# Token order of the routing rows, query blocks and combine selectors changed so that matmul weights are read contiguously

A Trainium2 kernel in raw Bass, reviewed for correctness before it was run.

## The reference

~~~python
import numpy as np
import jax
import jax.numpy as jnp
def _softmax(x, axis=-1):
    return jax.nn.softmax(x, axis=axis)
def _gelu(x):
    return jax.nn.gelu(x, approximate=True)
def _silu(x):
    return jax.nn.silu(x)
def _sigmoid(x):
    return jax.nn.sigmoid(x)
def _layernorm(x, axis=-1, eps=1e-05):
    m = jnp.mean(x, axis=axis, keepdims=True)
    v = jnp.var(x, axis=axis, keepdims=True)
    return (x - m) / jnp.sqrt(v + eps)
def _scatter_add(tgt, idx, src, axis=0):
    return tgt.at[idx].add(src)
def _segment_sum(src, seg, n):
    return jax.ops.segment_sum(src, seg, n)
kernel_name = 'mk_prb_d1_jaxref_r4_da2450'
def setup_inputs(seed: int=0):
    np.random.seed(seed)
    _w = jnp.asarray
    def _L0_attn_setup():
        import jax, jax.numpy as jnp
        import numpy as np
        EMBED_DIM = 256
        NUM_HEADS = 16
        HEAD_DIM = EMBED_DIM // NUM_HEADS
        def _sinusoid_pos_emb(seq_len, dim):
            pos = jnp.arange(seq_len, dtype=jnp.float32)
            idx = jnp.arange(dim // 2, dtype=jnp.float32)
            inv_freq = 1.0 / 10000.0 ** (2.0 * idx / dim)
            ang = pos[:, None] * inv_freq[None, :]
            return jnp.concatenate([jnp.sin(ang), jnp.cos(ang)], axis=-1)
        def _relative_shift(x):
            b, h, s, _ = x.shape
            x = jnp.pad(x, ((0, 0), (0, 0), (0, 0), (1, 0)))
            x = x.reshape(b, h, s + 1, s)
            return x[:, :, 1:, :].reshape(b, h, s, s)
        key = jax.random.key(seed)
        ks = jax.random.split(key, 12)
        D = EMBED_DIM
        sc = 1.0 / np.sqrt(D)
        inp = {'x': jax.random.normal(ks[0], (2, 512, D), dtype=jnp.float32)}
        for i, name in enumerate(['Wq', 'Wk', 'Wv', 'Wp', 'Wo']):
            inp[name] = jax.random.normal(ks[1 + i], (D, D), dtype=jnp.float32) * sc
            inp['b' + name[1].lower()] = jnp.zeros((D,), dtype=jnp.float32)
        inp['u'] = jax.random.normal(ks[6], (1, NUM_HEADS, 1, HEAD_DIM), dtype=jnp.float32) * 0.05
        inp['v'] = jax.random.normal(ks[7], (1, NUM_HEADS, 1, HEAD_DIM), dtype=jnp.float32) * 0.05
        return inp
    _L0_attn_in = _L0_attn_setup()
    def _L0_ffn_setup():
        import jax, jax.numpy as jnp
        import numpy as np
        N, T, D = (4, 1024, 256)
        NUM_EXPERTS = 8
        EXPERT_CAP = 2.0
        MLP_RATIO = 4
        HIDDEN = MLP_RATIO * D
        key = jax.random.key(seed)
        k1, k2, k3, k4 = jax.random.split(key, 4)
        x = jax.random.normal(k1, (N, T, D), dtype=jnp.float32)
        gate_w = jax.random.truncated_normal(k2, -2.0, 2.0, (D, NUM_EXPERTS), dtype=jnp.float32) * 0.02
        w1 = jax.random.normal(k3, (NUM_EXPERTS, D, HIDDEN), dtype=jnp.float32) * 0.02
        w2 = jax.random.normal(k4, (NUM_EXPERTS, HIDDEN, D), dtype=jnp.float32) * 0.02
        return {'x': x, 'gate_w': gate_w, 'w1': w1, 'w2': w2}
    _L0_ffn_in = _L0_ffn_setup()
    _d = {'L0_attn_x': _L0_attn_in['x'], 'L0_attn_Wq': _L0_attn_in['Wq'], 'L0_attn_bq': _L0_attn_in['bq'], 'L0_attn_Wk': _L0_attn_in['Wk'], 'L0_attn_bk': _L0_attn_in['bk'], 'L0_attn_Wv': _L0_attn_in['Wv'], 'L0_attn_bv': _L0_attn_in['bv'], 'L0_attn_Wp': _L0_attn_in['Wp'], 'L0_attn_bp': _L0_attn_in['bp'], 'L0_attn_Wo': _L0_attn_in['Wo'], 'L0_attn_bo': _L0_attn_in['bo'], 'L0_attn_u': _L0_attn_in['u'], 'L0_attn_v': _L0_attn_in['v'], 'L0_ffn_gate_w': _L0_ffn_in['gate_w'], 'L0_ffn_w1': _L0_ffn_in['w1'], 'L0_ffn_w2': _L0_ffn_in['w2']}
    _x0 = _d['L0_attn_x']
    _d['L0_attn_x'] = jax.random.normal(jax.random.fold_in(jax.random.key(seed), 1), (32, 512, 256), dtype=_x0.dtype)
    del _x0
    return _d
def reference(L0_attn_x, L0_attn_Wq, L0_attn_bq, L0_attn_Wk, L0_attn_bk, L0_attn_Wv, L0_attn_bv, L0_attn_Wp, L0_attn_bp, L0_attn_Wo, L0_attn_bo, L0_attn_u, L0_attn_v, L0_ffn_gate_w, L0_ffn_w1, L0_ffn_w2):
    def _L0_attn_ref(x, Wq, bq, Wk, bk, Wv, bv, Wp, bp, Wo, bo, u, v):
        import jax, jax.numpy as jnp
        import numpy as np
        EMBED_DIM = 256
        NUM_HEADS = 16
        HEAD_DIM = EMBED_DIM // NUM_HEADS
        def _sinusoid_pos_emb(seq_len, dim):
            pos = jnp.arange(seq_len, dtype=jnp.float32)
            idx = jnp.arange(dim // 2, dtype=jnp.float32)
            inv_freq = 1.0 / 10000.0 ** (2.0 * idx / dim)
            ang = pos[:, None] * inv_freq[None, :]
            return jnp.concatenate([jnp.sin(ang), jnp.cos(ang)], axis=-1)
        def _relative_shift(x):
            b, h, s, _ = x.shape
            x = jnp.pad(x, ((0, 0), (0, 0), (0, 0), (1, 0)))
            x = x.reshape(b, h, s + 1, s)
            return x[:, :, 1:, :].reshape(b, h, s, s)
        B, S, D = x.shape
        H, P = (NUM_HEADS, HEAD_DIM)
        def heads(t):
            return t.reshape(B, S, H, P).transpose(0, 2, 1, 3)
        q = heads(x @ Wq + bq)
        k = heads(x @ Wk + bk)
        val = heads(x @ Wv + bv)
        pos = _sinusoid_pos_emb(S, D) @ Wp + bp
        pos = pos.reshape(S, H, P).transpose(1, 0, 2)
        content_score = jnp.einsum('bhsp,bhtp->bhst', q + u, k)
        pos_score = jnp.einsum('bhsp,htp->bhst', q + v, pos)
        pos_score = _relative_shift(pos_score)
        score = (content_score + pos_score) / jnp.sqrt(jnp.float32(P))
        weights = jax.nn.softmax(score, axis=-1)
        out = jnp.einsum('bhst,bhtp->bhsp', weights, val)
        out = out.transpose(0, 2, 1, 3).reshape(B, S, D)
        return out @ Wo + bo
    def _L0_ffn_ref(x, gate_w, w1, w2):
        import jax, jax.numpy as jnp
        import numpy as np
        N, T, D = (4, 1024, 256)
        NUM_EXPERTS = 8
        EXPERT_CAP = 2.0
        MLP_RATIO = 4
        HIDDEN = MLP_RATIO * D
        x = x.astype(jnp.float32)
        n, t, d = x.shape
        k = int(EXPERT_CAP * t / NUM_EXPERTS)
        scores = jnp.einsum('ntd,de->nte', x, gate_w)
        probs = jax.nn.softmax(scores, axis=-1)
        probs = jnp.transpose(probs, (0, 2, 1))
        g, m = jax.lax.top_k(probs, k)
        xin = jax.vmap(lambda xb, mb: xb[mb])(x, m)
        h = jax.nn.gelu(jnp.einsum('nekd,edf->nekf', xin, w1))
        h = jnp.einsum('nekf,efd->nekd', h, w2)
        weighted = g[..., None] * h
        flat_idx = (m + jnp.arange(n, dtype=m.dtype)[:, None, None] * t).reshape(-1)
        out = jnp.zeros((n * t, d), dtype=jnp.float32).at[flat_idx].add(weighted.reshape(-1, d))
        out = out.reshape(n, t, d)
        return out.astype(jnp.bfloat16)
    x = L0_attn_x
    xn = _layernorm(x, axis=-1)
    x = x + _L0_attn_ref(xn, L0_attn_Wq, L0_attn_bq, L0_attn_Wk, L0_attn_bk, L0_attn_Wv, L0_attn_bv, L0_attn_Wp, L0_attn_bp, L0_attn_Wo, L0_attn_bo, L0_attn_u, L0_attn_v) + _L0_ffn_ref(xn, L0_ffn_gate_w, L0_ffn_w1, L0_ffn_w2)
    return x
_drawn_inputs = setup_inputs
def setup_inputs(seed=0):
    import zlib
    import numpy as np
    out = dict(_drawn_inputs(seed))
    spreads = {'L0_attn_bq': (0.0, 0.747),
     'L0_attn_bk': (0.0, 0.8),
     'L0_attn_bv': (0.0, 0.1),
     'L0_attn_bp': (0.0, 0.8),
     'L0_attn_bo': (0.0, 0.1)}
    factors = {'L0_attn_u': 8.0, 'L0_attn_v': 8.0}
    for name, (base, spread) in spreads.items():
        noise = np.random.default_rng([zlib.crc32(name.encode()), seed]).standard_normal(out[name].shape)
        drawn = base * np.exp(spread * noise) if base else spread * noise
        out[name] = jnp.asarray(drawn.astype(out[name].dtype))
    for name, factor in factors.items():
        out[name] = (out[name] * factor).astype(out[name].dtype)
    return out
~~~

## The kernel before

This version passed the check below.

Parts that the change does not touch are left out, as marked.

~~~python
from contextlib import ExitStack
import numpy as np
import concourse.bass as bass
from concourse import mybir
ALU = mybir.AluOpType
ACT = mybir.ActivationFunctionType
F32 = mybir.dt.float32
F32R = mybir.dt.float32r
BF16 = mybir.dt.bfloat16
AX_X = mybir.AxisListType.X
P = 128
D = 256
DC = D // P
B = 32
S = 512
TT = S // P
H = 16
HD = D // H
NQ = 4
QH = H // NQ
PH = 2
NP = H // PH
PR = PH * HD
COPIES = P // PR
NE = 8
F = 1024
FC = F // P
CAP = 2 * S // NE
HALF = B // 2
GB = 4
NG = B // GB
EPS = 1e-5
NEG = -3.0e38
SPLITS = ((0, 0), (0, 1), (1, 0))
# ... lines 35 to 51 left out
class Memory:
    def __init__(self, nc, ctx, phase):
        self.nc, self.ctx, self.phase = nc, ctx, phase
    def sb(self, name, shape, dt=F32):
        return self.ctx.enter_context(self.nc.sbuf_tensor(f"{self.phase}_{name}", shape, dt))
    def ps(self, name, shape):
        return self.ctx.enter_context(self.nc.psum_tensor(f"{self.phase}_{name}", shape, F32))
    def sem(self, name):
        return self.ctx.enter_context(self.nc.semaphore(f"{self.phase}_{name}"))
def shape_constants():
# ... lines 62 to 67 left out
    slots = np.tile(np.arange(CAP, dtype=np.float32), (P, 1))
# ... lines 69 to 75 left out
def norm_phase(nc, x, gate_w, ident_d, xn_d, xt_d, gate):
    with ExitStack() as ctx:
# ... lines 78 to 105 left out
        with nc.Block() as block:
            @block.sync
            def _(sp):
                sp.dma_start(ident[:, :], ident_d).then_inc(const_in, 16)
                sp.dma_start(gw[:, :, :], gate_w.rearrange("(c p) e -> p c e", p=P)).then_inc(const_in, 16)
                def body(i):
                    for s in range(2):
# ... lines 113 to 115 left out
                        wait_alone(sp, low, b + 1)
                        sp.dma_start(xt_d[bass.ds(b, 1)].rearrange("o p k c t -> p (o k) c t"), xts[:, s].bitcast(F32)).then_inc(stored[s], 16)
                first_apart(sp, B // 2, body)
                for s in range(2):
                    sp.wait_ge(stored[s], 32 * (B // 2))
            @block.gpsimd
            def _(pool):
# ... lines 123 to 129 left out
            def _(dve):
# ... lines 131 to 135 left out
                def low_part(b, s):
                    dve.wait_ge(high, b + 1)
                    dve.tensor_tensor(xts[:, s, 1], tp[:, s], xts[:, s, 0].bitcast(F32), ALU.subtract).then_inc(low, 1)
                def body(i):
                    for s in range(2):
# ... lines 141 to 151 left out
                        dve.wait_ge(recip, b + 1)
                        wait(dve, stored[s], i * 32)
                        wait(dve, turned, b - 1)
                        for t in range(TT):
                            ins = dve.tensor_scalar(xn[:, s, t], xin[:, s, t], mv[:, s, t, 0:1], rstd[:, s, t:t + 1],
# ... lines 157 to 161 left out
            def _(act):
                act.wait_ge(split, 1)
                def keep_scores(b, s):
                    act.wait_ge(scored, b + 1)
                    act.activation(gate[:, bass.ds(b, 1)], gp[:, s:s + 1, 0:TT * NE].rearrange("p o (t e) -> p o t e", e=NE),
                                   ACT.Copy).then_inc(kept, 1)
                def body(i):
                    for s in range(2):
                        b = i * 2 + s
                        act.wait_ge(aggr, (b + 1) * TT)
                        act.activation(sd[:, s], mv[:, s, :, 1], ACT.Sqrt, bias=eps[:, :]).then_inc(root, 1)
                        act.wait_ge(turned, b + 1)
                        wait(act, stored[s], i * 32)
                        act.activation(xts[:, s, 0], tp[:, s], ACT.Copy).then_inc(high, 1)
                        if not (isinstance(i, int) and i == 0):
                            keep_scores(b - 2, s)
# ... lines 178 to 181 left out
            def _(pe):
# ... lines 183 to 193 left out
                def body(i):
                    for s in range(2):
# ... lines 196 to 198 left out
                        for c in range(DC):
                            for t in range(TT):
                                ins = pe.transpose(tp[:, s, c, t * P:(t + 1) * P], xn[:, s, t, c * P:(c + 1) * P], ident[:, :])
                        ins.then_inc(turned, 1)
                        if not (isinstance(i, int) and b == 0):
                            scores(b - 1, 1 - s)
                first_apart(pe, B // 2, body)
                scores(B - 1, 1)
def route_phase(nc, ident_d, gate, slot_t, slot_d, prob_d):
    with ExitStack() as ctx:
        m = Memory(nc, ctx, "route")
        ident = m.sb("ident", [P, P])
        top = m.sb("top", [P, B * TT])
        den = m.sb("den", [P, B * TT])
        inv = m.sb("inv", [P, B * TT])
        probs = m.sb("probs", [P, B, TT, NE])
        by_tile = m.sb("by_tile", [P, TT, B, NE])
        rows = m.sb("rows", [P, 2, S])
        work = m.sb("work", [P, 2, S])
        best = m.sb("best", [P, 2, 8])
        mask = m.sb("mask", [P, 2, S])
        ones = m.sb("ones", [P, S])
        order = m.sb("order", [P, 2, S])
        slot = m.sb("slot", [P, 2, S])
        slot_b = m.sb("slot_b", [P, 2, S], BF16)
        tp = m.ps("tp", [P, 2, S])
        tb = m.ps("tb", [P, 2, S])
        const_in = m.sem("const_in")
        step = m.sem("step")
        exped = m.sem("exped")
        turned = m.sem("turned")
        row = m.sem("row")
        taken = [m.sem(f"taken{h}") for h in range(2)]
        slotted = m.sem("slotted")
        back = m.sem("back")
        stored = m.sem("stored")
        g3 = gate[:, :, :, :].rearrange("p b t e -> p (b t) e")
        p3 = probs[:, :, :, :].rearrange("p b t e -> p (b t) e")
        with nc.Block() as block:
            @block.sync
            def _(sp):
                sp.dma_start(ident[:, :], ident_d).then_inc(const_in, 16)
                wait_alone(sp, row, 2)
                sp.dma_start(prob_d.rearrange("(h r) t -> r h t", h=2), rows[:, :, :]).then_inc(stored, 16)
                wait_alone(sp, slotted, 2)
                sp.dma_start(slot_d.rearrange("(h r) t -> r h t", h=2), slot_b[:, :, :]).then_inc(stored, 16)
                wait_alone(sp, stored, 32)
            @block.vector
            def _(dve):
                dve.memset(ones[:, :], 1.0)
                dve.tensor_reduce(top[:, :], g3, AX_X, ALU.max).then_inc(step, 1)
                dve.wait_ge(step, 1)
                spread = top[:, :].unsqueeze(2).to_broadcast([P, B * TT, NE])
                dve.tensor_tensor(p3, g3, spread, ALU.subtract).then_inc(step, 1)
                dve.wait_ge(exped, 1)
                dve.tensor_reduce(den[:, :], p3, AX_X, ALU.add).then_inc(step, 1)
                dve.wait_ge(step, 3)
                dve.reciprocal(inv[:, :], den[:, :]).then_inc(step, 1)
                dve.wait_ge(step, 4)
                dve.tensor_tensor(by_tile[:, :, :, :].rearrange("p t b e -> p b t e"), probs[:, :, :, :],
                                  inv[:, :].rearrange("p (b t) -> p b t", t=TT).unsqueeze(3).to_broadcast([P, B, TT, NE]),
                                  ALU.mult).then_inc(step, 1)
                dve.wait_ge(turned, 1)
                for h in range(2):
                    dve.tensor_copy(rows[:, h], tp[:, h]).then_inc(row, 1)
                dve.wait_ge(row, 2)
                for k in range(CAP // 8):
                    for h in range(2):
                        src = rows if k == 0 else work
                        if k:
                            dve.wait_ge(taken[h], 2 * k)
                        dve.max(best[:, h], src[:, h]).then_inc(taken[h], 1)
                    for h in range(2):
                        src = rows if k == 0 else work
                        dve.wait_ge(taken[h], 2 * k + 1)
                        dve.match_replace(work[:, h], best[:, h], src[:, h], -1.0).then_inc(taken[h], 1)
                for h in range(2):
                    dve.wait_ge(taken[h], 2 * (CAP // 8))
                    dve.tensor_scalar(mask[:, h], work[:, h], 0.0, None, ALU.is_lt).then_inc(taken[h], 1)
                    dve.wait_ge(taken[h], 2 * (CAP // 8) + 1)
                    dve.tensor_tensor_scan(order[:, h], ones[:, :], mask[:, h], 0.0, ALU.mult, ALU.add).then_inc(taken[h], 1)
                    dve.wait_ge(taken[h], 2 * (CAP // 8) + 2)
                    dve.tensor_tensor(order[:, h], order[:, h], mask[:, h], ALU.mult).then_inc(taken[h], 1)
                    dve.wait_ge(taken[h], 2 * (CAP // 8) + 3)
                    dve.tensor_scalar(slot_b[:, h], order[:, h], -1.0, None, ALU.add)
                    dve.tensor_scalar(slot[:, h], order[:, h], -1.0, None, ALU.add).then_inc(slotted, 1)
                dve.wait_ge(back, 1)
                for h in range(2):
                    dve.tensor_copy(slot_t[:, h * HALF:(h + 1) * HALF].rearrange("p b t e -> p t b e"),
                                    tb[:, h].rearrange("p (t b e) -> p t b e", t=TT, e=NE))
            @block.scalar
            def _(act):
                act.wait_ge(step, 2)
                act.activation(p3, p3, ACT.Exp).then_inc(exped, 1)
            @block.tensor
            def _(pe):
                pe.wait_ge(const_in, 16)
                pe.wait_ge(step, 5)
                for h in range(2):
                    for t in range(TT):
                        ins = pe.transpose(tp[:, h, t * P:(t + 1) * P],
                                           by_tile[:, t, h * HALF:(h + 1) * HALF, :].rearrange("p b e -> p (b e)"), ident[:, :])
                ins.then_inc(turned, 1)
                pe.wait_ge(slotted, 2)
                for h in range(2):
                    for t in range(TT):
                        ins = pe.transpose(tb[:, h, t * P:(t + 1) * P], slot[:, h, t * P:(t + 1) * P], ident[:, :])
                ins.then_inc(back, 1)
def gather_phase(nc, slots_d, slot_t, xn_d, xin_d):
    with ExitStack() as ctx:
        m = Memory(nc, ctx, "gather")
        slots = m.sb("slots", [P, CAP])
        xn = m.sb("xn", [P, 2, TT, D])
# ... lines 312 to 329 left out
        with nc.Block() as block:
            @block.sync
            def _(sp):
                sp.dma_start(slots[:, :], slots_d).then_inc(const_in, 16)
                def body(i):
                    for s in range(2):
# ... lines 336 to 338 left out
                        for c in range(DC):
                            sp.dma_start(xin_d[:, bass.ds(b, 1), :, c].rearrange("e o p k -> p (o e) k"), out[:, s, c]).then_inc(stored[s], 16)
                first_apart(sp, B // 2, body)
                for s in range(2):
                    sp.wait_ge(stored[s], 32 * (B // 2))
            @block.gpsimd
            def _(pool):
# ... lines 346 to 352 left out
            def _(dve):
                dve.wait_ge(const_in, 16)
                def evacuate(b, s, turn):
                    wait(dve, stored[s], turn * 32)
                    for k in (0, 2):
                        dve.wait_ge(gathered, b * 4 + k + 1)
# ... lines 359 to 372 left out
            def _(act):
                def evacuate(b, s, turn):
                    wait(act, stored[s], turn * 32)
                    for k in (1, 3):
                        act.wait_ge(gathered, b * 4 + k + 1)
                        act.activation(out[:, s, k // 2, 4:8], gp[:, s, k].rearrange("p (e k) -> p e k", e=4),
                                       ACT.Copy).then_inc(out_b, 1)
                def body(i):
                    for s in range(2):
                        b = i * 2 + s
                        act.wait_ge(x_in[s], (i + 1) * 16)
                        wait(act, gathered, (b - 1) * 4)
                        act.activation(xs[:, s, 0], xn[:, s], ACT.Copy).then_inc(high, 1)
                        if not (isinstance(i, int) and b == 0):
                            evacuate(b - 1, 1 - s, i + s - 1)
# ... lines 388 to 407 left out
def attention_phase(nc, w, consts, xt_d, xs_d, att_d, sums_d):
    sin_d, ident_d, keep_d = consts
    LEAD = 5
    LAG = 2
    NX = 8
    NW = 2
    BH = 2 * H
    PAIRS = 2 * NP
    Q_AHEAD = 4
    K_AHEAD = 1
    ITERS = B // 2
    with ExitStack() as ctx:
        m = Memory(nc, ctx, "att")
        ident = m.sb("ident", [P, P])
        keep = m.sb("keep", [P, PH])
        bias_u = m.sb("bias_u", [P, NP])
        bias_v = m.sb("bias_v", [P, NP])
        bias_k = m.sb("bias_k", [P, NP])
        bias_p = m.sb("bias_p", [P, NP])
        raw = m.sb("raw", [P, 3, NP])
        bv = m.sb("bv", [P, D])
        wq = m.sb("wq", [P, 2, DC, NP, P], F32R)
        wk = m.sb("wk", [P, 2, DC, NP, P], F32R)
        wv = m.sb("wv", [P, 2, DC, D], F32R)
        pos = m.sb("pos", [P, NP, S], F32R)
        shifted = m.sb("shifted", [P, NX, TT, S])
        wst = shifted[:, 2].rearrange("p t s -> p (t s)").rearrange("p (k c n) -> p k c n", k=4, c=DC)
        wpd = shifted[:, 1].rearrange("p t s -> p (t s)").rearrange("p (c q n) -> p c q n", c=DC, q=NP)
        sinus = shifted[:, 0].rearrange("p t s -> p (t s)")[:, 0:DC * S].rearrange("p (c s) -> p c s", c=DC)
        xt = m.sb("xt", [P, 2, 2, DC, S], F32R)
        qd = m.sb("qd", [P, 2, 2, S], F32R)
        kd = m.sb("kd", [P, 2, S], F32R)
        qu = m.sb("qu", [P, 8, S], F32R)
        qv = m.sb("qv", [P, 4, S], F32R)
        val = m.sb("val", [P, 2, TT, H, HD + 1])
        xo = m.sb("xo", [P, NW, TT, S + 1])
        mn = m.sb("mn", [P, NX, TT])
        pt = m.sb("pt", [P, TT, S])
        osb = m.sb("osb", [P, 2, QH, P])
        xp = m.ps("xp", [P, 2, S])
        sp_ = m.ps("sp", [P, 2, S])
        tp = m.ps("tp", [P, 2, S])
        op = m.ps("op", [P, S])
        mp = m.ps("mp", [P, S])
        const_in = m.sem("const_in")
        set_up = m.sem("set_up")
        set_hi = m.sem("set_hi")
        p_full = m.sem("p_full")
        p_hi = m.sem("p_hi")
        p_lo = m.sem("p_lo")
        ones_set = m.sem("ones_set")
        edge_set = m.sem("edge_set")
# ... lines 460 to 498 left out
        with nc.Block() as block:
            @block.sync
            def _(sp):
                sp.dma_start(ident[:, :], ident_d).then_inc(const_in, 16)
                sp.dma_start(keep[:, :], keep_d).then_inc(const_in, 16)
                sp.dma_start(sinus, sin_d.rearrange("(c p) t -> p c t", p=P)).then_inc(const_in, 16)
                for k, name in enumerate(("Wq", "Wk", "Wv", "Wp")):
                    sp.dma_start(wst[:, k], w[name].rearrange("(c p) n -> p c n", p=P)).then_inc(const_in, 16)
                for copy in range(COPIES):
                    rows = slice(PR * copy, PR * (copy + 1))
                    for to, name in ((raw[rows, 0], "bq"), (raw[rows, 1], "u"), (raw[rows, 2], "v"),
                                     (bias_k[rows], "bk"), (bias_p[rows], "bp")):
                        sp.dma_start(to, columns(w[name]), allow_slow_non_contiguous=True).then_inc(const_in, 16)
                sp.dma_start(bv[:, :], w["bv"].partition_broadcast(P)).then_inc(const_in, 16)
                def load_xt(b, s):
# ... lines 514 to 524 left out
                def store_o(i, q):
# ... lines 526 to 528 left out
                    for t in range(TT):
                        sp.dma_start(dst[q % NQ, :, :, t * P:(t + 1) * P], osb[32 * t:32 * t + HD, q % 2]).then_inc(o_stored[q % 2], 16)
                    for t in range(TT):
                        row = 32 * t + HD
                        sp.dma_start(sums_d[at].rearrange("o (q h) t -> (o q) h t", q=NQ)[q % NQ:q % NQ + 1, :, t * P:(t + 1) * P],
                                     osb[row:row + 1, q % 2]).then_inc(o_stored[q % 2], 16)
                load_xt(0, 0)
                load_xt(1, 1)
                sp.wait_ge(p_lo, 2 * NP)
                sp.wait_ge(set_up, SET_UP)
                for k in range(LEAD - 1):
# ... lines 540 to 542 left out
                def body(i):
                    first = isinstance(i, int) and i == 0
                    last = isinstance(i, int) and i == ITERS - 1
                    for kk in range(BH):
# ... lines 547 to 550 left out
                        if kk % H == H - 2 and not last:
                            wait_alone(sp, k_full, i * PAIRS + (kk // H + 1) * NP)
                            load_xt(i * 2 + 2 + kk // H, kk // H)
                        if kk % QH == 0 and not (first and kk < 2 * QH):
                            store_o(i, kk // QH - 2)
                ends_apart(sp, ITERS, body)
                store_o(ITERS - 1, 2 * NQ - 2)
                store_o(ITERS - 1, 2 * NQ - 1)
                for k in range(2):
                    sp.wait_ge(o_stored[k], B * NQ // 2 * 2 * TT * 16)
            @block.gpsimd
            def _(pool):
                pool.memset(val[:, :, :, :, :], 0.0).then_inc(ones_set, 1)
                wait_alone(pool, ones_set, 1)
                pool.memset(val[:, :, :, :, HD:HD + 1], 1.0).then_inc(ones_set, 1)
                pool.memset(xo[:, :, :, 0:1], 0.0).then_inc(edge_set, 1)
                wait_alone(pool, const_in, 16 * CONST_LOADS)
                def keep_head(dst, src, h):
                    return pool.tensor_scalar(dst, src.bitcast(F32), keep[:, h:h + 1], None, ALU.mult)
                def masks(i, p):
                    v = i * PAIRS + p
                    wait_alone(pool, q_low, v * 2 + 2)
                    for h in range(PH):
                        wait_alone(pool, x_full, (v * PH + h - 3) * 2)
                        keep_head(qv[:, (p * PH + h) % 4], qd[:, p % 2, 1], h).then_inc(qv_ready, 1)
                    for h in range(PH):
                        wait_alone(pool, s_full, (v * PH + h - 7) * TT)
                        keep_head(qu[:, (p * PH + h) % 8], qd[:, p % 2, 0], h).then_inc(qu_ready, 1)
                for p in range(Q_AHEAD):
                    masks(0, p)
                def body(i):
                    last = isinstance(i, int) and i == ITERS - 1
                    for kk in range(1, BH, 2):
                        p = queries_at(kk, last)
                        if p is not None:
                            masks(i, p)
                ends_apart(pool, ITERS, body)
            @block.scalar
            def _(act):
                act.wait_ge(const_in, 16 * CONST_LOADS)
                for c in range(DC):
                    act.activation(of_copies(wq[:, 0, c]), copies(wst[:, 0, c]), ACT.Copy).then_inc(set_hi, 1)
                    act.activation(of_copies(wk[:, 0, c]), copies(wst[:, 1, c]), ACT.Copy).then_inc(set_hi, 1)
                    act.activation(of_copies(wpd[:, c]), copies(wst[:, 3, c]), ACT.Copy).then_inc(set_hi, 1)
                act.activation(wv[:, 0], wst[:, 2], ACT.Copy).then_inc(set_hi, 1)
                for p in range(NP):
                    act.wait_ge(p_full, p + 1)
                    act.activation(pos[:, p], (mp, op)[p % 2][:, :], ACT.Identity, bias=bias_p[:, p:p + 1]).then_inc(p_hi, 1)
                def q_highs(i, p):
                    v = i * PAIRS + p
                    act.wait_ge(q_full, v + 1)
                    wait(act, qu_ready, (v - 1) * PH)
                    for k, bias in enumerate((bias_u, bias_v)):
                        act.activation(qd[:, p % 2, k], mp[:, :], ACT.Identity, bias=bias[:, p % NP:p % NP + 1]).then_inc(q_high, 1)
                def k_highs(i, p):
                    v = i * PAIRS + p
                    act.wait_ge(k_full, v + 1)
                    wait(act, s_full, (v - 1) * PH * TT)
                    act.activation(kd[:, p % 2], mp[:, :], ACT.Identity, bias=bias_k[:, p % NP:p % NP + 1]).then_inc(k_high, 1)
                def x_evacuate(i, kk, half):
                    if half == 0 and not (isinstance(i, int) and i * BH + kk < NW):
                        slot, turn = of_slot(kk - NW)
                        act.wait_ge(x_written[slot], (i * (BH // NX) + turn + 1) * 16)
                    act.wait_ge(x_full, (i * BH + kk) * 2 + half + 1)
                    act.activation(xo[:, kk % NW, 2 * half:2 * half + 2, 1:S + 1], xp[:, :, :], ACT.Copy).then_inc(x_out, 1)
                def exponential(i, kk, t):
                    act.wait_ge(added, (i * BH + kk) * TT + t + 1)
                    act.activation(shifted[:, kk % NX, t], shifted[:, kk % NX, t], ACT.Exp, bias=mn[:, kk % NX, t:t + 1],
                                   scale=-1.0).then_inc(exp_done, 1)
                def t_evacuate(i, kk):
                    n = i * BH + kk
                    act.wait_ge(t_full, (n + 1) * TT)
                    wait(act, o_full, n)
                    act.activation(pt[:, TT - 1], tp[:, 1], ACT.Copy).then_inc(t_out_act, 1)
                def o_evacuate(i, q):
                    u = i * 2 * NQ + q
                    act.wait_ge(o_full, (u + 1) * QH)
                    wait(act, o_stored[q % 2], (u - q % 2) * (TT * 16))
                    act.activation(osb[:, q % 2].rearrange("p h t -> p (h t)"), op[:, :], ACT.Copy).then_inc(o_out, 1)
                act.wait_ge(set_up, 2)
                act.wait_ge(edge_set, 1)
# ... lines 632 to 669 left out
            def _(dve):
# ... lines 671 to 683 left out
                KEY_LOWS = (slice(PR, 2 * PR), slice(3 * PR, P))
                QUERY_LOWS = slice(2 * PR, P)
# ... lines 686 to 689 left out
                def q_lows(i, p):
                    v = i * PAIRS + p
                    dve.wait_ge(q_high, v * 2 + 2)
                    for k, bias in enumerate((bias_u, bias_v)):
                        to_low(qd[:, p % 2, k], bias[:, p % NP:p % NP + 1], QUERY_LOWS).then_inc(q_low, 1)
                def k_lows(i, p):
                    dve.wait_ge(k_high, i * PAIRS + p + 1)
                    for rows in KEY_LOWS:
                        to_low(kd[:, p % 2], bias_k[:, p % NP:p % NP + 1], rows).then_inc(k_low, 1)
                def stage_v(i, bb, half):
                    b = i * 2 + bb
                    dve.wait_ge(v_full, b * 2 + half + 1)
                    wait(dve, o_full, (b - 1) * H)
                    dve.tensor_tensor(val[:, bb % 2, 2 * half:2 * half + 2, :, 0:HD],
                                      mp[:, :].rearrange("p (t h v) -> p t h v", t=2, h=H),
                                      bv[:, :].rearrange("p (h v) -> p h v", h=H).unsqueeze(1).to_broadcast([P, 2, H, HD]),
                                      ALU.add).then_inc(v_ready, 1)
                def add(i, kk, t):
                    n = i * BH + kk
                    if t == 0:
                        slot, turn = of_slot(kk)
                        wait_alone(dve, x_shifted[slot], (i * (BH // NX) + turn + 1) * 16)
                    wait_alone(dve, s_full, n * TT + t + 1)
                    dve.tensor_tensor_reduce(out=shifted[:, kk % NX, t], in0=sp_[:, t % 2], in1=shifted[:, kk % NX, t], scale=-0.25,
                                             scalar=-NEG, op0=ALU.add, op1=ALU.min,
                                             accum_out=mn[:, kk % NX, t:t + 1]).then_inc(added, 1)
                def t_evacuate(i, kk, t):
                    n = i * BH + kk
                    dve.wait_ge(t_full, n * TT + t + 1)
                    if t == 0:
                        wait(dve, o_full, n)
                    dve.tensor_copy(pt[:, t], tp[:, t % 2]).then_inc(t_out_dve, 1)
                dve.wait_ge(ones_set, 2)
                stage_v(0, 0, 0)
# ... lines 724 to 749 left out
            def _(pe):
# ... lines 751 to 757 left out
                pe.wait_ge(set_up, SET_UP)
                pe.wait_ge(p_lo, 2 * NP)
                def project(weight, p, sem):
                    s = p // NP % 2
# ... lines 762 to 766 left out
                def project_q(i, p, k_done, v_done):
                    pe.wait_ge(xt_in[p // NP % 2], (i + p // PAIRS + 1) * 16)
                    wait(pe, k_low, (i * PAIRS + k_done) * 2)
                    wait(pe, v_ready, v_done)
                    project(wq, p, q_full)
                def project_k(i, p, q_done):
                    pe.wait_ge(q_low, (i * PAIRS + q_done) * 2)
                    project(wk, p, k_full)
                def project_v(i, bb, half, k_done):
                    s = bb % 2
                    wait(pe, k_low, (i * PAIRS + k_done) * 2)
                    wait(pe, v_ready, (i * 2 + bb) * 2 + half)
                    for t in range(2):
                        tok = (2 * half + t) * P
                        for k, (wi, xi) in enumerate(SPLITS):
                            for c in range(DC):
                                ins = pe.matmul(mp[:, t * D:(t + 1) * D], xt[:, s, xi, c, tok:tok + P], wv[:, wi, c, :],
                                                start=(k == 0 and c == 0), stop=(k == 2 and c == DC - 1))
                    ins.then_inc(v_full, 1)
                def position(i, kk, half):
                    n = i * BH + kk
                    if half == 0:
                        pe.wait_ge(qv_ready, n + 1)
                    wait(pe, x_out, n * 2 + half)
                    rows = qv[:, kk % 4].rearrange("p (q t) -> p t q", t=TT)
                    for t in range(2):
                        ins = pe.matmul(xp[:, t, :], rows[:, 2 * half + t], pos[:, kk // PH % NP, :], start=True, stop=True)
                    ins.then_inc(x_full, 1)
                def content(i, kk, t):
                    n = i * BH + kk
                    if t == 0:
                        pe.wait_ge(qu_ready, n + 1)
                        pe.wait_ge(k_low, (i * PAIRS + kk // PH + 1) * 2)
                    wait(pe, added, n * TT + t - 1)
                    rows = qu[:, kk % 8].rearrange("p (q t) -> p t q", t=TT)
                    pe.matmul(sp_[:, t % 2, :], rows[:, t], kd[:, kk // PH % 2, :], start=True, stop=True).then_inc(s_full, 1)
                def turn(i, kk, c):
                    n = i * BH + kk
                    pe.wait_ge(exp_done, (n + 1) * TT)
                    if c == 1:
                        wait(pe, t_out_act, n)
                    else:
                        wait(pe, t_out_dve, n * (TT - 1) + max(c - 1, 0))
                    for t in range(TT):
                        ins = pe.transpose(tp[:, c % 2, t * P:(t + 1) * P], shifted[:, kk % NX, t, c * P:(c + 1) * P], ident[:, :])
                    ins.then_inc(t_full, 1)
                def times_values(i, kk):
                    n = i * BH + kk
                    pe.wait_ge(v_ready, (i * 2 + kk // H + 1) * 2)
                    if kk % QH == 0:
                        wait(pe, o_out, i * 2 * NQ + kk // QH)
                    for c in range(TT):
                        if c < TT - 1:
                            pe.wait_ge(t_out_dve, n * (TT - 1) + c + 1)
# ... lines 821 to 867 left out
CONST_LOADS = 3 + 4 + COPIES * 5 + 1
SET_UP = 2 + 2 * DC + 1
# ... lines 870 to 1070 left out
def combine_phase(nc, x, Wo, bo, slot_col_d, slot_d, y_d, att_d, inv_d, out):
    with ExitStack() as ctx:
# ... lines 1073 to 1103 left out
        with nc.Block() as block:
# ... lines 1105 to 1124 left out
            def _(pool):
# ... lines 1126 to 1131 left out
                def body(i):
                    last = isinstance(i, int) and i == B // 2 - 1
                    for s in range(2):
# ... lines 1135 to 1137 left out
                        wait_alone(pool, b_in[s], (i + 1) * 64)
                        pool.tensor_tensor(att[:, s], att[:, s], inv[:, s], ALU.mult).then_inc(divided, 1)
                        wait_alone(pool, a_out, (b - 1) * 2)
                        pool.tensor_tensor(xb[:, s], xi[:, s], bob[:, :].unsqueeze(1).to_broadcast([P, TT, D]), ALU.add).then_inc(biased, 1)
                ends_apart(pool, B // 2, body)
            @block.vector
            def _(dve):
                dve.wait_ge(const_in, 48)
                def finish(b, s, turn):
                    dve.wait_ge(biased, b + 1)
                    wait(dve, stored[s], turn * 16)
                    for k in range(2):
                        dve.wait_ge(a_full, b * 2 + k + 1)
                        dve.tensor_tensor(res[:, s, 2 * k:2 * k + 2], ap[:, s, k], xb[:, s, 2 * k:2 * k + 2], ALU.add).then_inc(a_out, 1)
                    dve.wait_ge(a_out, b * 2 + 2)
                    for k in range(2):
                        dve.wait_ge(f_out, b * 2 + k + 1)
                        dve.tensor_tensor(res[:, s, 2 * k:2 * k + 2], res[:, s, 2 * k:2 * k + 2],
                                          ffn[:, s, 2 * k:2 * k + 2], ALU.add).then_inc(summed, 1)
                def body(i):
                    for s in range(2):
# ... lines 1159 to 1161 left out
                        for e in range(NE):
                            dve.tensor_scalar(hot[:, s, e], srow[:, s, e], slot_col[:, 0:1], None, ALU.is_equal).then_inc(placed, 1)
                        dve.wait_ge(y_high, b + 1)
                        dve.tensor_tensor(yh[:, s, 1], y[:, s], yh[:, s, 0].bitcast(F32), ALU.subtract).then_inc(y_low, 1)
# ... lines 1166 to 1170 left out
            def _(act):
                def evacuate(b, s):
                    wait(act, summed, (b - 1) * 2)
                    for k in range(2):
                        act.wait_ge(f_full, b * 2 + k + 1)
                        act.activation(ffn[:, s, 2 * k:2 * k + 2], fp[:, 2 * s + k], ACT.Copy).then_inc(f_out, 1)
                def store(b, s):
                    act.wait_ge(summed, (b + 1) * 2)
                    act.dma_start(out[bass.ds(b, 1)].rearrange("o (p t) d -> p (o t) d", p=P), res[:, s]).then_inc(stored[s], 16)
                def body(i):
                    first = isinstance(i, int)
                    for s in range(2):
                        b = i * 2 + s
                        act.wait_ge(y_in[s], (i + 1) * 16)
                        wait(act, f_full, (b - 1) * 2)
                        act.activation(yh[:, s, 0], y[:, s], ACT.Copy).then_inc(y_high, 1)
                        if not (first and b == 0):
                            evacuate(b - 1, 1 - s)
# ... lines 1189 to 1194 left out
                for s in range(2):
                    act.wait_ge(stored[s], B // 2 * 16)
            @block.tensor
            def _(pe):
                pe.wait_ge(const_in, 48)
                def body(i):
                    for s in range(2):
                        b = i * 2 + s
                        pe.wait_ge(b_in[s], (i + 1) * 64)
                        pe.wait_ge(divided, b + 1)
                        wait(pe, a_out, (b - 1) * 2)
                        for k in range(2):
                            for t in range(2):
                                tok = (2 * k + t) * P
                                for c in range(DC):
                                    ins = pe.matmul(ap[:, s, k, t], att[:, s, c, tok:tok + P], wo[:, c], start=(c == 0), stop=(c == DC - 1))
                            ins.then_inc(a_full, 1)
                        wait(pe, f_out, (b - 1) * 2)
                        pe.wait_ge(placed, (b + 1) * NE)
                        pe.wait_ge(y_low, b + 1)
                        for k in range(2):
                            for t in range(2):
                                for e in range(NE):
                                    rows = hot[:, s, e].rearrange("p (q t) -> p t q", t=TT)[:, 2 * k + t]
                                    for part in range(2):
                                        ins = pe.matmul(fp[:, 2 * s + k, t], rows, yh[:, s, part, e],
                                                        start=(e == 0 and part == 0), stop=(e == NE - 1 and part == 1))
                            ins.then_inc(f_full, 1)
                first_apart(pe, B // 2, body)
def build(nc, x, Wq, bq, Wk, bk, Wv, bv, Wp, bp, Wo, bo, u, v, gate_w, w1, w2, out):
    names = ("sinusoid", "ident", "slots", "slot_col", "keep")
    c = {n: nc.inline_tensor(a, name=f"const_{n}").ap() for n, a in zip(names, shape_constants())}
    xn_d = nc.dram_tensor("xn_d", [B, P, TT, D], F32).ap()
    xt_d = nc.dram_tensor("xt_d", [B, P, 2, DC, S], F32).ap()
    slot_d = nc.dram_tensor("slot_d", [B * NE, S], BF16).ap()
    prob_d = nc.dram_tensor("prob_d", [B * NE, S], F32).ap()
    xin_d = nc.dram_tensor("xin_d", [NE, B, P, DC, CAP], F32).ap()
    y_d = nc.dram_tensor("y_d", [B, CAP, NE, D], F32).ap()
    xs_d = nc.dram_tensor("xs_d", [8, S * (S + 1)], F32).ap()
    att_d = nc.dram_tensor("att_d", [B, D, S], F32).ap()
    sums_d = nc.dram_tensor("sums_d", [B, H, S], F32).ap()
    inv_d = nc.dram_tensor("inv_d", [B, H, S], F32).ap()
    with nc.sbuf_tensor("slot_t", [P, B, TT, NE], F32) as slot_t:
        with nc.sbuf_tensor("gate_scores", [P, B, TT, NE], F32) as gate:
# ... lines 1239 to 1246 left out
_INS = ["L0_attn_x", "L0_attn_Wq", "L0_attn_bq", "L0_attn_Wk", "L0_attn_bk", "L0_attn_Wv", "L0_attn_bv", "L0_attn_Wp",
        "L0_attn_bp", "L0_attn_Wo", "L0_attn_bo", "L0_attn_u", "L0_attn_v", "L0_ffn_gate_w", "L0_ffn_w1", "L0_ffn_w2"]
_OUTS = [((B, S, D), "float32")]
def kernel(**inputs):
# ... lines 1251 to 1256 left out
    for name in _INS:
        a = _np.ascontiguousarray(inputs[name])
        arrays[f"in_{name}_dram"] = a
        args.append(nc.dram_tensor(f"in_{name}_dram", a.shape, _mybir.dt.from_np(a.dtype), kind="ExternalInput").ap())
    for i, (shape, dtype) in enumerate(_OUTS):
        dt = _mybir.dt.from_np(_np.dtype(dtype))
        args.append(nc.dram_tensor(f"out_{i}_dram", shape, dt, kind="ExternalOutput").ap())
# ... lines 1264 to 1268 left out
~~~

## The change

The matmuls in attention and combine took their stationary operand through a stride of four elements. The change moves that reordering to the producers. The query masks are written as `[TT, P]` blocks, and `prob_d` and `slot_d` are stored with token `q*TT + t` at column `t*P + q`. The tensor engine can then load plain 128-column slices. ScalarE makes the reordered copy of the probabilities straight from PSUM, beside VectorE's natural-order copy that top-k needs.

~~~diff
--- before.py
+++ after.py
@@ -213,22 +213,24 @@
         inv = m.sb("inv", [P, B * TT])
         probs = m.sb("probs", [P, B, TT, NE])
         by_tile = m.sb("by_tile", [P, TT, B, NE])
         rows = m.sb("rows", [P, 2, S])
+        rows_p = m.sb("rows_p", [P, 2, TT, P])
         work = m.sb("work", [P, 2, S])
         best = m.sb("best", [P, 2, 8])
         mask = m.sb("mask", [P, 2, S])
         ones = m.sb("ones", [P, S])
         order = m.sb("order", [P, 2, S])
         slot = m.sb("slot", [P, 2, S])
-        slot_b = m.sb("slot_b", [P, 2, S], BF16)
+        slot_b = m.sb("slot_b", [P, 2, TT, P], BF16)
         tp = m.ps("tp", [P, 2, S])
         tb = m.ps("tb", [P, 2, S])
         const_in = m.sem("const_in")
         step = m.sem("step")
         exped = m.sem("exped")
         turned = m.sem("turned")
         row = m.sem("row")
+        row_p = m.sem("row_p")
         taken = [m.sem(f"taken{h}") for h in range(2)]
         slotted = m.sem("slotted")
         back = m.sem("back")
         stored = m.sem("stored")
@@ -237,12 +239,12 @@
         with nc.Block() as block:
             @block.sync
             def _(sp):
                 sp.dma_start(ident[:, :], ident_d).then_inc(const_in, 16)
-                wait_alone(sp, row, 2)
-                sp.dma_start(prob_d.rearrange("(h r) t -> r h t", h=2), rows[:, :, :]).then_inc(stored, 16)
+                wait_alone(sp, row_p, 2)
+                sp.dma_start(prob_d.rearrange("(h r) t -> r h t", h=2), rows_p.rearrange("r h t q -> r h (t q)")).then_inc(stored, 16)
                 wait_alone(sp, slotted, 2)
-                sp.dma_start(slot_d.rearrange("(h r) t -> r h t", h=2), slot_b[:, :, :]).then_inc(stored, 16)
+                sp.dma_start(slot_d.rearrange("(h r) t -> r h t", h=2), slot_b.rearrange("r h t q -> r h (t q)")).then_inc(stored, 16)
                 wait_alone(sp, stored, 32)
             @block.vector
             def _(dve):
                 dve.memset(ones[:, :], 1.0)
@@ -279,9 +281,10 @@
                     dve.tensor_tensor_scan(order[:, h], ones[:, :], mask[:, h], 0.0, ALU.mult, ALU.add).then_inc(taken[h], 1)
                     dve.wait_ge(taken[h], 2 * (CAP // 8) + 2)
                     dve.tensor_tensor(order[:, h], order[:, h], mask[:, h], ALU.mult).then_inc(taken[h], 1)
                     dve.wait_ge(taken[h], 2 * (CAP // 8) + 3)
-                    dve.tensor_scalar(slot_b[:, h], order[:, h], -1.0, None, ALU.add)
+                    dve.tensor_scalar(slot_b[:, h].rearrange("r t q -> r q t"), order[:, h].rearrange("r (q t) -> r q t", t=TT),
+                                      -1.0, None, ALU.add)
                     dve.tensor_scalar(slot[:, h], order[:, h], -1.0, None, ALU.add).then_inc(slotted, 1)
                 dve.wait_ge(back, 1)
                 for h in range(2):
                     dve.tensor_copy(slot_t[:, h * HALF:(h + 1) * HALF].rearrange("p b t e -> p t b e"),
@@ -289,8 +292,12 @@
             @block.scalar
             def _(act):
                 act.wait_ge(step, 2)
                 act.activation(p3, p3, ACT.Exp).then_inc(exped, 1)
+                act.wait_ge(turned, 1)
+                for h in range(2):
+                    act.activation(rows_p[:, h].rearrange("r t q -> r q t"), tp[:, h].rearrange("r (q t) -> r q t", t=TT),
+                                   ACT.Copy).then_inc(row_p, 1)
             @block.tensor
             def _(pe):
                 pe.wait_ge(const_in, 16)
                 pe.wait_ge(step, 5)
@@ -436,10 +443,10 @@
         sinus = shifted[:, 0].rearrange("p t s -> p (t s)")[:, 0:DC * S].rearrange("p (c s) -> p c s", c=DC)
         xt = m.sb("xt", [P, 2, 2, DC, S], F32R)
         qd = m.sb("qd", [P, 2, 2, S], F32R)
         kd = m.sb("kd", [P, 2, S], F32R)
-        qu = m.sb("qu", [P, 8, S], F32R)
-        qv = m.sb("qv", [P, 4, S], F32R)
+        qu = m.sb("qu", [P, 8, TT, P], F32R)
+        qv = m.sb("qv", [P, 4, TT, P], F32R)
         val = m.sb("val", [P, 2, TT, H, HD + 1])
         xo = m.sb("xo", [P, NW, TT, S + 1])
         mn = m.sb("mn", [P, NX, TT])
         pt = m.sb("pt", [P, TT, S])
@@ -565,9 +572,9 @@
                 pool.memset(val[:, :, :, :, HD:HD + 1], 1.0).then_inc(ones_set, 1)
                 pool.memset(xo[:, :, :, 0:1], 0.0).then_inc(edge_set, 1)
                 wait_alone(pool, const_in, 16 * CONST_LOADS)
                 def keep_head(dst, src, h):
-                    return pool.tensor_scalar(dst, src.bitcast(F32), keep[:, h:h + 1], None, ALU.mult)
+                    return pool.tensor_scalar(dst, src.bitcast(F32).rearrange("p (q t) -> p t q", t=TT), keep[:, h:h + 1], None, ALU.mult)
                 def masks(i, p):
                     v = i * PAIRS + p
                     wait_alone(pool, q_low, v * 2 + 2)
                     for h in range(PH):
@@ -787,20 +794,18 @@
                     n = i * BH + kk
                     if half == 0:
                         pe.wait_ge(qv_ready, n + 1)
                     wait(pe, x_out, n * 2 + half)
-                    rows = qv[:, kk % 4].rearrange("p (q t) -> p t q", t=TT)
                     for t in range(2):
-                        ins = pe.matmul(xp[:, t, :], rows[:, 2 * half + t], pos[:, kk // PH % NP, :], start=True, stop=True)
+                        ins = pe.matmul(xp[:, t, :], qv[:, kk % 4, 2 * half + t], pos[:, kk // PH % NP, :], start=True, stop=True)
                     ins.then_inc(x_full, 1)
                 def content(i, kk, t):
                     n = i * BH + kk
                     if t == 0:
                         pe.wait_ge(qu_ready, n + 1)
                         pe.wait_ge(k_low, (i * PAIRS + kk // PH + 1) * 2)
                     wait(pe, added, n * TT + t - 1)
-                    rows = qu[:, kk % 8].rearrange("p (q t) -> p t q", t=TT)
-                    pe.matmul(sp_[:, t % 2, :], rows[:, t], kd[:, kk // PH % 2, :], start=True, stop=True).then_inc(s_full, 1)
+                    pe.matmul(sp_[:, t % 2, :], qu[:, kk % 8, t], kd[:, kk // PH % 2, :], start=True, stop=True).then_inc(s_full, 1)
                 def turn(i, kk, c):
                     n = i * BH + kk
                     pe.wait_ge(exp_done, (n + 1) * TT)
                     if c == 1:
@@ -1214,9 +1219,9 @@
                         pe.wait_ge(y_low, b + 1)
                         for k in range(2):
                             for t in range(2):
                                 for e in range(NE):
-                                    rows = hot[:, s, e].rearrange("p (q t) -> p t q", t=TT)[:, 2 * k + t]
+                                    rows = hot[:, s, e, (2 * k + t) * P:(2 * k + t + 1) * P]
                                     for part in range(2):
                                         ins = pe.matmul(fp[:, 2 * s + k, t], rows, yh[:, s, part, e],
                                                         start=(e == 0 and part == 0), stop=(e == NE - 1 and part == 1))
                             ins.then_inc(f_full, 1)
~~~

## The check

The check is the build for the chip, then a run in the instruction-level simulator with its race detector on. The run must end, and the outputs must be finite and agree with the reference within bounds. The ways it can end:

A. it passes
B. a data race: two accesses to the same memory (SBUF, PSUM or DRAM) that nothing orders, a PSUM bank conflict among them
C. a semaphore race: a wait that different increments can meet, or an increment or clear that is not ordered with a wait and can change what the wait sees
D. deadlock or hang: instructions wait on each other for ever, whether the build finds the cycle, the simulator stops, or the run times out
E. NaN or inf turns up in an output or on the way
F. wrong values: finite, but they differ from the reference by more than the check allows
G. a read of memory that was never written or still holds another tile's data, or an access out of bounds
H. the build refuses the kernel: no space, an operand or instruction that the hardware rules do not allow, or a check of the builder such as low-precision accumulation
I. the chip stops the program with an error

## The review, before the run

**Least trusted: `tp` in `route_phase`.** It is `[P, 2, S]` in F32, so each `h` fills one 2 KiB PSUM bank on all 128 partitions.
- Before the change only VectorE read it: `dve.wait_ge(turned, 1)`, then `dve.tensor_copy(rows[:, h], tp[:, h])` for h = 0, 1.
- The change adds a second reader: `act.wait_ge(turned, 1)`, then `act.activation(rows_p[:, h]..., tp[:, h]...)` for h = 0, 1.
- Both engines are released by the same increment and take bank 0 first, then bank 1. Nothing makes ScalarE wait on `row`, and nothing makes VectorE wait on `row_p`.
- Each read is 512 elements per partition. The page "VectorE: DVE Perf Modes" gives about (120+512)/0.96 ≈ 658 ns for VectorE and (172+512)/1.2 ≈ 570 ns for ScalarE. The two streams overlap on bank 0 and again on bank 1.

As a pure data hazard, read against read is harmless. PSUM is stricter: the Trainium skill's "PSUM — Partial Sum Buffer" page states that two engines on one bank and quadrant collide even when both only read.

The rest of the shown kernel keeps to this rule:
- `q_lows` waits `q_high, v * 2 + 2`, so both ScalarE reads of `mp` finish before VectorE reads it.
- In `norm_phase`, `low_part` waits `high`.
- In `gather_phase`, VectorE takes banks 0 and 2, and ScalarE takes 1 and 3.

The new pair is the only shown place where the two engines read one bank unordered. The remaining doubt is whether the detector counts two reads.

**Second doubt: build.** `rows_p.rearrange(...)` and `slot_b.rearrange(...)` are called on the tensor itself. Every other shown rearrange of an on-chip tensor indexes first, as in `probs[:, :, :, :].rearrange`. If the handle lacks that method, the build stops. This looks less likely than the bank conflict.

**Token order, worked out.**
- `tp` column `n` is natural token `n`. `rows_p[:, h, t, q]` receives column `q*TT + t`, so `prob_d` column `t*P + q` holds token `q*TT + t`.
- `slot_b` applies the same map to `order`, so the two DRAM tensors agree. A gate lookup pairing them column by column is unaffected. Their consumer in the expert phase is not shown.
- The old combine took `hot` columns `q*TT + 2k + t` for tile `2k + t`. The new slice `(2 * k + t) * P` reads the same tokens from the permuted row. The output still stores `(p t)`, so it matches.
- `slot` and `slot_t` stay in natural order, which the gather needs against `xn_d`.

**Attention.** `keep_head` writes `[P, TT, P]` from `"p (q t) -> p t q"`. `qv[:, kk % 4, 2 * half + t]` and `qu[:, kk % 8, t]` then give the same 128 queries as before. Both sides of the masking have shape `[128, 4, 128]`. Ring depths 4 and 8, their waits and their increments are unchanged, and the waits protect whole slots.

**Semaphores.**
- `turned` receives one increment and has two waiters at 1.
- `row_p` receives two increments, and SP waits for 2 before the `prob_d` store.
- `row` still receives two, which VectorE waits for.
- `slotted` receives two. The uncounted `slot_b` write still precedes the counted `slot` write on the same engine, as in the passing version.
- `stored` still reaches 32. No cycle of waits appears.

**Memory and dtypes.** `rows_p` adds 4 KiB per partition to a phase using roughly 45 KiB, so space is ample. `rows_p` and `slot_b` are each fully written (4 × 128 per half) before their stores. The strided bf16 write goes to SBUF, so PSUM's word rule does not apply. Slot numbers -1 to 127 are exact in bf16.

**Numerics.** The matmuls see the same values in the same order. Only a gate sum over tokens could be reordered, and a one-hot selector leaves one nonzero term.

Chances: A 0.31, B 0.52, C 0.01, D 0.01, E 0.01, F 0.03, G 0.01, H 0.09, I 0.01.

Forecast: B

## The result

The version failed with a data race.

~~~text
PsumBankConflict: PSUM bank conflict (core 0): Activation READ(route_tp) and the earlier DVE READ(route_tp) both use PSUM bank 0, partitions 0-31, and nothing orders them: the earlier instruction is DVE instruction #458 and engine Activation is only synchronized with DVE instructions through #457. Two engines may not access one 2048-byte PSUM bank within the same 32-partition quadrant at the same time, reads included and whether or not their bytes overlap (here partitions 0-127 on DVE and 0-127 on Activation): the bank is one single-ported RAM per partition and the hardware does not arbitrate. On trn2 the NEFF runs to completion and NRT reports TRAINIUM_NC_ERROR_TYPE_PSUM_COLLISION (NRT_EXEC_COMPLETED_WITH_ERR, code 1004), a colliding read can return corrupted data and a colliding Activation or DVE write is mostly dropped; measured for every pairing of a PE write, an Activation read or write and a DVE read or write in one block, clean across quadrants and across banks. Order the two with a semaphore wait, or put them on different banks. (neuron-cc's scheduler fences such pairs, in a pass concourse does not run; Tile serializes the accesses to each PSUM bank.)
Prior Instruction I-514 : DVE TensorCopy wait:S[route_turned]>=1 out=[dt.float32@route_rows_set:[[1024, 128], [1, 512]]] in=[dt.float32@route_tp_set:[[1024, 128], [1, 512]]]  update:S[route_row]++1
Current Instruction I-669 : ACT Activation wait:S[route_turned]>=1 out=[dt.float32@route_rows_p_set:[[1024, 128], [1, 128], [128, 4]]] in=[dt.float32@route_tp_set:[[1024, 128], [1, 512]], 0, 1, 0] func=ActivationFunctionType.Copy  update:S[route_row_p]++1
~~~

## The repair

A later version passed the same check. Against the failing version:

~~~diff
--- before.py
+++ after.py
@@ -287,21 +287,21 @@
                     dve.tensor_scalar(slot[:, h], order[:, h], -1.0, None, ALU.add).then_inc(slotted, 1)
                 dve.wait_ge(back, 1)
                 for h in range(2):
                     dve.tensor_copy(slot_t[:, h * HALF:(h + 1) * HALF].rearrange("p b t e -> p t b e"),
                                     tb[:, h].rearrange("p (t b e) -> p t b e", t=TT, e=NE))
             @block.scalar
             def _(act):
                 act.wait_ge(step, 2)
                 act.activation(p3, p3, ACT.Exp).then_inc(exped, 1)
-                act.wait_ge(turned, 1)
                 for h in range(2):
-                    act.activation(rows_p[:, h].rearrange("r t q -> r q t"), tp[:, h].rearrange("r (q t) -> r q t", t=TT),
+                    act.wait_ge(row, h + 1)
+                    act.activation(rows_p[:, h].rearrange("r t q -> r q t"), rows[:, h].rearrange("r (q t) -> r q t", t=TT),
                                    ACT.Copy).then_inc(row_p, 1)
             @block.tensor
             def _(pe):
                 pe.wait_ge(const_in, 16)
                 pe.wait_ge(step, 5)
                 for h in range(2):
                     for t in range(TT):
                         ins = pe.transpose(tp[:, h, t * P:(t + 1) * P],
                                            by_tile[:, t, h * HALF:(h + 1) * HALF, :].rearrange("p b e -> p (b e)"), ident[:, :])
~~~

## Why

**The fault.** In `route_phase`, `tp = m.ps("tp", [P, 2, S])` holds 1024 F32 per partition. Each half `tp[:, h]` is 512 × 4 = 2048 bytes, which is one whole PSUM bank, on all 128 partitions.

VectorE already read it: `dve.wait_ge(turned, 1)`, then `dve.tensor_copy(rows[:, h], tp[:, h]).then_inc(row, 1)`. The change gave ScalarE its own read: `act.wait_ge(turned, 1)`, then an `act.activation(rows_p[:, h]..., tp[:, h]..., ACT.Copy)`.

**What orders the two.** The single increment of `turned` comes from the last PE transpose into `tp`. It orders both reads after the PE writes, but it releases VectorE and ScalarE together. ScalarE never waits on `row`, and VectorE never waits on `row_p`, so neither read is ordered against the other.

**How the message comes about.** The two printed instructions carry the same wait, `S[route_turned]>=1`. Both take the same input, `[[1024, 128], [1, 512]]` of `route_tp`. One updates `route_row` and the other `route_row_p`. These are the h = 0 reads, since the report names bank 0.

ScalarE is known to be behind VectorE only through #457. The code explains that limit. PE waits `pe.wait_ge(step, 5)` before its transposes, so `turned` carries VectorE's progress only as far as the multiply into `by_tile`, which gives the fifth `step`. The VectorE copy, #458, comes after that. That #457 is this multiply is inferred from program order, because the tool does not print it.

The report stops at bank 0. The h = 1 pair on bank 1 has no ordering either, by the same lines.

**What the repair does.** Two lines in the ScalarE block carry it:
- The source changes from `tp[:, h]` to `rows[:, h]`. VectorE is then the only reader of `tp`, and it is already ordered after PE by `turned`. The shared bank access is gone, so this removes the conflict rather than hiding it.
- `act.wait_ge(row, h + 1)` makes that source safe. Half h of `rows` is written by VectorE's copy number h + 1, and each copy increments `row` once, in order on one engine. In the shown code `rows` is not written again. The `max` and `match_replace` instructions at k = 0 only read it, and SP now stores `rows_p`.

Removing `act.wait_ge(turned, 1)` is only tidying, because `row` already implies `turned`.

The values do not change. `rows` is an F32 copy of `tp`, and the permuting output pattern is the same. SP still waits for `row_p` to reach 2. The price is that each ScalarE copy now starts after the matching VectorE copy.

**What had nothing to do with it.** The repair leaves every other part of the change as it was, and that version passed:
- the `slot_b` layout
- the `[TT, P]` query blocks
- `keep_head`
- the contiguous matmul weights
- the combine slice
- calling `rearrange` directly on the tensors

**What is not settled.** Keeping ScalarE's read of `tp` and adding only `act.wait_ge(row, h + 1)` should also order the pair bank by bank. That was not run. It would need no change of source, so the evidence does not say that reading from SBUF was necessary.

## On a chip

Yes, if the two reads overlap in time: the PSUM page and the tool message both say that ScalarE and VectorE reads of one bank and quadrant raise `PSUM_COLLISION` (status 1004) and can return wrong data. Here that could corrupt `rows`, from which the top-k choice is made, or `rows_p`, from which `prob_d` is stored. Overlap is likely because one increment releases both engines, but no chip run of this kernel is shown.

## The review in hindsight

The review was right in both letter and place. The deciding step was "Both engines are released by the same increment and take bank 0 first, then bank 1", joined to the PSUM rule that reads count and to the fact that ScalarE does not wait on `row` and VectorE does not wait on `row_p`.

One real flaw is the weight left on A. "The remaining doubt is whether the detector counts two reads" kept A at 0.31, although the PSUM rule it cited names VectorE and ScalarE reads as a collision, and the passing code it listed already kept such reads apart.

The build doubt over `rows_p.rearrange(...)` was fair to raise. The repaired version, which keeps that call, passed.

## What to carry to other kernels

When a change lets a second engine read a PSUM tile that another engine already reads, treat read against read as a hazard. Look for a wait between the two readers, not only between each reader and the writer. A shared "ready" semaphore orders both after the producer and releases them together. Things to look for are a wait by the second reader on the first reader's completion semaphore, bank by bank, a second copy taken from the SBUF result behind that semaphore, or banks that the two engines do not share at all.
